# A change to a kernel

A Trainium2 kernel in Tile for eight cores. Each change is traced through the code before it is run; then its result is given, and at the end why.

## The inputs

From the reference program:

~~~python
kernel_name = 'mk_adj_preln_d4_adj_128_4bd874'
~~~

The reference program's inputs, by name, type and shape, before any split over the cores:

~~~text
x: bfloat16 [32, 512, 128]
adj: bfloat16 [512, 512]
L0_gnn_W: bfloat16 [2, 128, 128]
L0_gnn_e: bfloat16 [1, 256]
L0_gnn_bias: bfloat16 [128]
L1_gnn_Theta1: bfloat16 [640, 128]
L1_gnn_bias: bfloat16 [128]
L2_gnn_psi_w: bfloat16 [128, 128]
L2_gnn_psi_b: bfloat16 [128]
L2_gnn_phi1_w: bfloat16 [256, 128]
L2_gnn_phi1_b: bfloat16 [128]
L2_gnn_phi2_w: bfloat16 [128, 128]
L2_gnn_phi2_b: bfloat16 [128]
L3_gnn_q: bfloat16 [128, 128]
L3_gnn_k: bfloat16 [128, 128]
L3_gnn_v: bfloat16 [128, 128]
~~~

## The kernel

This version passes the check below.

~~~python
from contextlib import ExitStack
import concourse.bass as bass
import concourse.tile as tile
from concourse import mybir
from concourse.libnrt import PhysicalAddress, get_dma_mask_from_physical, logical_to_physical_core_id
BF = mybir.dt.bfloat16
F32 = mybir.dt.float32
I32 = mybir.dt.int32
ALU = mybir.AluOpType
ACT = mybir.ActivationFunctionType
AX = mybir.AxisListType
ENG = mybir.EngineType
NB = 4
NT = 4
P = 128
N = 512
EPS = 1e-5
BIG = float(2 ** 53)
ORDER = """
W2_0:-:A:- m0:-:V:- W2_1:-:V:- m1:-:V:- W2_3:-:A:- m2:-:V:- W2_2:-:A:- m3:-:V:- pc:0:P:1 em:-:V:- exc:-:V:-
pc:1:P:2 gva:-:G:- mq3:-:V:- mq2:-:A:- tot:-:P:3 mq1:-:V:- fill:18:P:4 th5:-:V:- hr:0:V:- mq0:-:A:- Wd:-:G:-
Hs1:-:G:- Hs4:-:V:- sq0:1:A:- Hs2:-:V:- pc:2:P:4 Hs3:-:V:- phwd:0:P:5 sq0:0:A:- Hs0:-:V:- phw1:0:P:6 rowc:-:V:-
pv0:1:P:7 RT2:-:G:- fill:3:P:0 sq0:2:A:- pv0:0:P:0 pc:3:P:3 RT0:-:V:- RT1:-:G:- lv0:1:A:- lv0:0:A:- hr:2:V:-
pv0:2:P:1 sq0:3:A:- ms0_0:-:P:7 ms1_0:-:P:0 rs0:1:G:- RT3:-:V:- hr:3:A:- ms0_1:-:P:- gvb:-:V:- ms0_2:-:P:-
lv0:2:V:- RTB:-:V:- hr:1:A:- psl:-:P:4 gvc:-:V:- ms0_3:-:P:- rs0:0:G:- pV0:-:P:1 tgt:-:V:- sc0:-:V:- bf:-:G:-
DW:-:G:- pV1:-:P:3 hwd:0:A:- mx0:-:V:- C0:-:V:- rs0:2:G:- phwd:2:P:2 Ee0:-:A:- pS0a:-:P:4 mx1:-:V:- pms:-:A:-
pS1a:-:P:5 hw1:0:V:- phwd:3:P:7 Ee1:-:A:- Tq:-:G:- ptr:-:P:1 ed:-:V:- hwd:2:A:- tot1:-:V:- phwd:1:P:6 tot2:-:V:-
pb:-:P:3 ms1_1:-:P:- rec:-:V:- hwd:1:V:- ms1_2:-:P:- eek:-:A:- ms1_3:-:P:- phi2c:-:G:- wk:-:V:- phw1:3:P:2
b2c:-:V:- sc1:-:V:- pS3a:-:P:6 Rw0:-:A:- phw1:1:P:3 Rw1:-:A:- pS0b:-:P:- pS3b:-:P:- hw1:1:A:- C1:-:V:-
pS1b:-:P:- pS2a:-:P:1 pS2b:-:P:- pS0c:-:P:- pS2c:-:P:- ST0:-:V:- pS1c:-:P:- ST2:-:A:- pS3c:-:P:- pv0:3:P:0
ST1:-:V:- phw1:2:P:3 Db0:-:G:- S0:1:P:4 ST3:-:V:- S0:0:P:1 Db2:-:G:- S1:0:P:- Db1:-:G:- S1:1:P:- lv0:3:V:-
hw1:2:V:- S2:1:P:- Db3:-:G:- S3:1:P:- rs0:3:G:- S2:0:P:- Sd:1:P:- S3:0:P:- xb:1:V:- S0:2:P:5 S1:2:P:- hwd:3:A:-
Sd:0:P:- hw1:3:V:- jm:1:P:- qkT0:-:P:6 S2:2:P:- xb:0:V:- sqa:1:A:- S0:3:P:0 S1:3:P:- qkT:-:V:- pva:1:P:3
hra:1:V:- jm:0:P:- lva:1:A:- S2:3:P:- sqa:0:A:- S3:3:P:- rsa:1:G:- Sd:3:P:- hra:0:A:- M0:-:P:2 S3:2:P:- xb:3:V:-
Sd:2:P:- pva:0:P:7 pba:1:P:6 M:-:V:- jm:3:P:- lva:0:V:- ha:1:V:- fill:7:P:3 rsa:0:G:- sqa:3:A:- xb:2:V:-
pz:1:P:3 pq0:1:P:2 z:1:A:- hra:3:V:- pva:3:P:7 pba:0:P:6 jm:2:P:- lva:3:V:- ha:0:V:- pq1:1:P:- hra:2:A:-
rsa:3:G:- sqa:2:A:- pr0:1:P:3 q:1:V:- pz:0:P:7 pba:3:P:6 z:0:V:- pva:2:P:2 pr1:1:P:- lva:2:V:- ha:3:V:-
rsa:2:G:- pq0:0:P:7 r1:1:A:- pq1:0:P:- open:-:G:- xr:1:G:- pba:2:P:2 q:0:A:- pr0:0:P:6 ha:2:V:- cen:1:P:-
pz:3:P:3 sqb:1:A:- pr1:0:P:- z:3:A:- hrb:1:V:- pvb:1:P:7 pq0:3:P:2 r1:0:V:- lvb:1:A:- pq1:3:P:- rsb:1:G:-
cen:0:P:- q:3:A:- xr:0:G:- pz:2:P:3 pr0:3:P:7 hrb:0:A:- z:2:V:- pq0:2:P:6 pbb:1:P:2 sqb:0:A:- pr1:3:P:- hb:1:V:-
pvb:0:P:3 pf:1:P:2 r1:3:A:- lvb:0:V:- pq1:2:P:- f:1:V:- rsb:0:G:- py:1:P:3 xr:3:G:- q:2:V:- ps0:1:P:7 y:1:A:-
pr0:2:P:2 cen:3:P:- pbb:0:P:6 sqb:3:A:- ps1:1:P:- hb:0:V:- hrb:3:A:- pf:0:P:3 r2:1:A:- pvb:3:P:6 pr1:2:P:-
lvb:3:V:- f:0:A:- rsb:3:G:- phi2:1:P:- r1:2:V:- py:0:P:6 sqc:1:A:- px:1:P:7 y:0:A:- cen:2:P:- xr:2:G:- xt:1:V:-
pbb:3:P:3 hrc:1:A:- pvc:1:P:2 ps0:0:P:6 lvc:1:V:- hb:3:V:- ps1:0:P:- sqb:2:A:- rsc:1:G:- hrb:2:V:- pf:3:P:7
r2:0:A:- pvb:2:P:2 pbc:1:P:4 lvb:2:V:- fill:3:P:3 f:3:A:- hc:1:V:- rsb:2:G:- px:0:P:3 phi2:0:P:- xt:0:V:-
pg:1:P:2 sqc:0:A:- py:3:P:6 ps0:3:P:7 g:1:V:- hrc:0:A:- pbb:2:P:4 pvc:0:P:3 y:3:V:- sc00:1:P:2 lvc:0:A:-
sc01:1:P:1 rsc:0:G:- hb:2:V:- th00:1:A:- sc10:1:P:3 ps1:3:P:- th01:1:A:- th10:1:A:- pf:2:P:6 ex0:1:A:- r2:3:V:-
pbc:0:P:2 pu:1:P:4 sc11:1:P:1 hc:0:V:- f:2:A:- phi2:3:P:- mu0:1:G:- px:3:P:3 hv:1:V:- sqc:3:A:- py:2:P:7
xt:3:V:- pg:0:P:2 th11:1:A:- pvc:3:P:6 pu:0:P:4 g:0:A:- lvc:3:V:- y:2:V:- ps0:2:P:1 ex1:1:A:- sc11:0:P:3
hrc:3:V:- rsc:3:G:- sc10:0:P:6 U0:1:P:2 hv:0:V:- th10:0:A:- sc01:0:P:7 mu1:1:G:- th11:0:A:- ot0:1:V:- sc00:0:P:0
pbc:3:P:6 th01:0:A:- ps1:2:P:- hc:3:V:- th00:0:A:- ex1:0:A:- pu:3:P:4 r2:2:V:- pg:3:P:3 U1:1:P:2 ex0:0:A:-
g:3:V:- mu1:0:G:- phi2:2:P:- px:2:P:7 ot1:1:V:- send:1:G:- sqc:2:A:- sc10:3:P:6 xt:2:V:- sc11:3:P:0 hrc:2:A:-
pvc:2:P:1 sc00:3:P:3 mu0:0:V:- th10:3:A:- sc01:3:P:2 fill:1:P:7 lvc:2:A:- U1:0:P:7 hv:3:V:- th01:3:A:- rsc:2:G:-
U0:0:P:5 th00:3:A:- ot1:0:V:- fill:7:P:6 th11:3:A:- ot0:0:V:- send:0:G:- ex0:3:A:- pbc:2:P:6 fill:14:P:1
hc:2:V:- ex1:3:A:- mu0:3:V:- pg:2:P:1 pu:2:P:2 g:2:A:- U0:3:P:4 mu1:3:V:- hv:2:A:- sc00:2:P:3 ot0:3:V:-
sc10:2:P:7 th00:2:A:- U1:3:P:0 th10:2:A:- sc11:2:P:5 ot1:3:V:- send:3:G:- sc01:2:P:6 th11:2:A:- fill:41:P:1
th01:2:A:- ex1:2:A:- ex0:2:A:- mu1:2:V:- U1:2:P:1 mu0:2:V:- fill:4:P:2 ot1:2:V:- sendh1:2:G:- U0:2:P:2 ot0:2:V:-
sendh0:2:G:-
""".split()
def input_shard_spec():
    return {"x": (("core_a", "core_b", "hbm"), None, None)}
def kernel(tc, ins, outs):
    nc = tc.nc
    out = outs[0]
    groups = [list(range(8))]
    PE, V, S, G = nc.tensor, nc.vector, nc.scalar, nc.gpsimd
    def mm(o, l, r, start=False, stop=True):
        return PE.matmul(o, l, r, start=start, stop=stop, skip_group_check=True)
    with (
        tc.tile_pool(name="const", bufs=1) as cp,
        tc.tile_pool(name="banks", bufs=1, space=bass.MemoryType.PSUM) as pp,
    ):
        def ct(shape, dt, name):
            return cp.tile(shape, dt, name=name)
        nc.scalar.preload_act_table_set("exp_and_others")
        adj = ct([P, NT, N], BF, "adj")
        adj_src = ins["adj"][:, :].rearrange("(p t) j -> p t j", t=NT)
        xT = ct([P, NB, N], BF, "xT")
        adjT = ct([P, NT, N], BF, "adjT")
        e_row, e_col = ct([1, 256], BF, "e_row"), ct([P, 2], BF, "e_col")
        W, Th = ct([P, 2, P], BF, "W"), ct([P, 5, P], BF, "Th")
        nc.sync.dma_start(out=adj[:, 0:2, :], in_=adj_src[:, 0:2, :])
        nc.scalar.dma_start(out=adj[:, 2:4, :], in_=adj_src[:, 2:4, :])
        nc.scalar.dma_start(out=e_row[:], in_=ins["L0_gnn_e"][:, :])
        nc.scalar.dma_start(out=e_col[:], in_=ins["L0_gnn_e"][0, :].rearrange("(k p) -> p k", p=P))
        for b in range(NB):
            nc.sync.dma_start_transpose(out=xT[:, b:b + 1, :], in_=ins["x"][b, :, :])
            if b == 1:
                nc.sync.dma_start(out=W[:], in_=ins["L0_gnn_W"][:, :, :].rearrange("k f g -> f k g"))
        vecs = ct([P, 5], BF, "vecs")
        for i, n in enumerate(("L1_gnn_bias", "L2_gnn_psi_b", "L2_gnn_phi1_b", "L2_gnn_phi2_b", "L0_gnn_bias")):
            nc.sync.dma_start(out=vecs[:, i:i + 1], in_=ins[n][:].unsqueeze(1))
        psi = ct([P, P], BF, "psi")
        nc.sync.dma_start(out=psi[:], in_=ins["L2_gnn_psi_w"][:, :])
        phi2 = ct([P, P], BF, "phi2")
        nc.sync.dma_start(out=phi2[:], in_=ins["L2_gnn_phi2_w"][:, :])
        phi1 = ct([P, 2, P], BF, "phi1")
        nc.sync.dma_start(out=phi1[:], in_=ins["L2_gnn_phi1_w"][:, :].rearrange("(k f) g -> f k g", f=P))
        nc.sync.dma_start(out=Th[:], in_=ins["L1_gnn_Theta1"][:, :].rearrange("(m f) g -> f m g", f=P))
        qkv = ct([P, 3, P], BF, "qkv")
        for i, n in enumerate(("L3_gnn_q", "L3_gnn_k", "L3_gnn_v")):
            nc.sync.dma_start(out=qkv[:, i, :], in_=ins[n][:, :])
        b2b = ct([P, P], BF, "b2b")
        nc.sync.dma_start(out=b2b[:], in_=ins["L2_gnn_phi2_b"][:].unsqueeze(0).to_broadcast([P, P]))
        def halves(t):
            return t[:].rearrange("p a n -> p (a n)").rearrange("p (i t n) -> p i t n", i=2, t=NT)
        for t in range(NT):
            nc.sync.dma_start_transpose(out=halves(adjT)[:, t // 2, :, (t % 2) * P:(t % 2 + 1) * P],
                                        in_=ins["adj"][t::NT, :])
        onesb = ct([P, N], BF, "onesb")
        V.memset(onesb[:], 1.0)
        onesf = ct([P, P], F32, "onesf")
        V.memset(onesf[:], 1.0)
        iok_i = ct([P, 256], I32, "iok_i")
        G.iota(iok_i[:], pattern=[[1, 256]], base=0, channel_multiplier=0)
        tri = ct([P, P], F32, "tri")
        G.affine_select(out=tri[:], in_=onesf[:], compare_op=ALU.is_gt, fill=0.0, base=0,
                        pattern=[[1, P]], channel_multiplier=-1)
        ident = ct([P, P], BF, "ident")
        G.affine_select(out=ident[:], in_=onesb[:, :P], compare_op=ALU.is_equal, fill=0.0, base=0,
                        pattern=[[-1, P]], channel_multiplier=1)
        iok = ct([P, 256], BF, "iok")
        G.tensor_copy(iok[:], iok_i[:])
        jm = ct([P, P], BF, "jm")
        V.memset(jm[:], -1.0 / P)
        jp = ct([P, P], BF, "jp")
        V.memset(jp[:], 1.0 / P)
        cen = ct([P, P], BF, "cen")
        G.tensor_tensor(out=cen[:], in0=ident[:], in1=jm[:], op=ALU.add)
        iop_i = ct([P, 2], I32, "iop_i")
        G.iota(iop_i[:], pattern=[[P, 2]], base=1, channel_multiplier=1)
        iop = ct([P, 2], F32, "iop")
        G.tensor_copy(iop[:], iop_i[:])
        capc = ct([P, 2], F32, "capc")
        G.memset(capc[:], 1.0e6)
        G.affine_select(out=capc[:, 1:2], in_=capc[:, 1:2], compare_op=ALU.not_equal, fill=-1.0, base=-(P - 1),
                        pattern=[[0, 1]], channel_multiplier=1)
        bigr = ct([1, P], BF, "bigr")
        V.memset(bigr[:], -BIG)
        epst = ct([P, 1], F32, "epst")
        V.memset(epst[:], EPS)
        mhalf = ct([P, NT], F32, "mhalf")
        V.memset(mhalf[:], -0.5)
        exc = ct([P, 5], F32, "exc")
        V.memset(exc[:, 0:1], 0.0)
        hv = [ct([P, NT, P + 1], BF, f"hv{b}") for b in range(NB)]
        for b in range(NB):
            G.memset(hv[b][:, :, P:P + 1], 1.0)
        warm = pp.tile([P, N], F32, name="k0")
        for i in range(8):
            mm(warm[:], onesb[:, 0:P], onesb[:], start=True)
        def bt(shape, dt, name):
            return [ct(shape, dt, f"{name}{b}") for b in range(NB)]
        R = {}
        h_, sq, lv, rs0 = bt([P, N], BF, "h"), bt([P, N], BF, "sq"), bt([P, NT], F32, "lv"), bt([P, NT], F32, "rs0")
        rs_ = bt([P, NT], BF, "rs")
        qf, zz = bt([P, NT, P], BF, "qf"), bt([P, NT, P], BF, "zz")
        hw1, hwd = bt([P, NT, P], BF, "hw1"), bt([P, NT, P], BF, "hwd")
        xb, r1, xr, r2 = (bt([P, N], BF, n) for n in ("xb", "r1", "xr", "r2"))
        xt, th, ex, ot = bt([P, NT, P], F32, "xt"), bt([P, NT, N], F32, "th"), bt([P, NT, N], BF, "ex"), bt([P, NT, P], BF, "ot")
        every = bt([P, 7, NT * P], BF, "every")
        rin, hr = bt([P, NT], F32, "rin"), bt([P, N], BF, "hr")
        mq, m = ex[0], ex[1]
        RT, RTB = (ex[2][:, 2 * i:2 * i + 2, :].rearrange("p a (c k) -> p (a c) k", k=256) for i in range(2))
        C, Rw = (ex[3][:, 2 * i:2 * i + 2, :] for i in range(2))
        sc = [th[0][:, 2 + i, :] for i in range(2)]
        Ee = th[1][:, 2, :].rearrange("p (k c) -> p k c", k=2)
        Hs = th[2][:, 2:4, :].rearrange("p a c -> p (a c)").bitcast(BF)[:, 0:1280].rearrange("p (t k) -> p t k", t=5)
        W2, ST = (ct([P, NT, N], BF, n) for n in ("W2", "ST"))
        Db, DW = (ct([P, NT, P], BF, n) for n in ("Db", "DW"))
        cnt, rc_, em, val = (ct([P, NT], F32, n) for n in ("cnt", "rc_", "em", "val"))
        th5, xs, rowc = ct([P, 5], F32, "th5"), ct([P, NT], F32, "xs"), ct([P, NT, 3], BF, "rowc")
        tgt, ext, cap, nmx, ed, sm, eek, tot, wk = (
            ct([P, 2], F32, n) for n in ("tgt", "ext", "cap", "nmx", "ed", "sm", "eek", "tot", "wk"))
        Wd, phi2c, M = (ct([P, P], BF, n) for n in ("Wd", "phi2c", "M"))
        b2c, pm = (ct([P, 1], F32, n) for n in ("b2c", "pm"))
        scr = ct([P, P], F32, "scr")
        Tq, t24 = ct([P, 3, P], BF, "Tq"), ct([P, P], F32, "t24")
        bf = ct([P, 5], F32, "bf")
        qkT = ct([P, 2 * P], BF, "qkT")
        B = {}
        def flat(t):
            return t[:].rearrange("p t f -> p (t f)")
        def bank(o, b, k, name=None):
            B[name or o, b] = pp.tile([P, N], F32, name=f"k{k}")
            return B[name or o, b]
        def evac(e, out, in_, bias=None, relu=False):
            if e is S:
                if bias is None:
                    S.activation(out, in_, ACT.Relu if relu else ACT.Copy)
                else:
                    S.activation(out, in_, ACT.Relu if relu else ACT.Identity, bias=bias)
            elif relu:
                if bias is None:
                    V.tensor_scalar(out=out, in0=in_, scalar1=0.0, scalar2=None, op0=ALU.max)
                else:
                    V.tensor_scalar(out=out, in0=in_, scalar1=bias, scalar2=0.0, op0=ALU.add, op1=ALU.max)
            elif bias is not None:
                V.tensor_scalar(out=out, in0=in_, scalar1=bias, scalar2=None, op0=ALU.add)
            else:
                V.tensor_copy(out, in_)
        def tok(o, lhs, w, start=True):
            for t in range(NT):
                mm(o[:, t * P:(t + 1) * P], lhs[:, t::NT], w, start=(start and t == 0))
        steps = {}
        def step(*names):
            def reg(f):
                for i, n in enumerate(names):
                    steps[n] = (f, i)
                return f
            return reg
        @step("m0", "m1", "m2", "m3")
        def _(e, b, k, t):
            e.tensor_scalar(out=m[:, t, :], in0=adj[:, t, :], scalar1=0.0, scalar2=0.0,
                            op0=ALU.is_gt, op1=ALU.add, accum_out=cnt[:, t:t + 1])
        @step("exc")
        def _(e, b, k, i):
            e.tensor_tensor_scan(out=exc[:, 1:5], data0=onesf[:, 0:NT], data1=cnt[:], initial=0.0,
                                 op0=ALU.mult, op1=ALU.add)
        @step("tot")
        def _(e, b, k, i):
            mm(bank("pst", b, k)[:, 0:5], tri[:], exc[:, 4:5].to_broadcast([P, 5]), start=True)
        @step("th5")
        def _(e, b, k, i):
            e.tensor_tensor(out=th5[:], in0=B["pst", b][:, 0:5], in1=exc[:], op=ALU.add)
        @step("Hs0", "Hs1", "Hs2", "Hs3", "Hs4")
        def _(e, b, k, t):
            if t < NT:
                e.tensor_scalar(out=Hs[:, t, :], in0=iok[:], scalar1=th5[:, t:t + 1], scalar2=None, op0=ALU.is_ge)
            else:
                e.tensor_scalar(out=Hs[:, t, :], in0=iok[:], scalar1=th5[:, t:t + 1], scalar2=-1.0,
                                op0=ALU.is_ge, op1=ALU.mult)
        @step("RT0", "RT1", "RT2", "RT3")
        def _(e, b, k, t):
            e.tensor_tensor(out=RT[:, t, :], in0=Hs[:, t, :], in1=Hs[:, t + 1, :],
                            op=ALU.subtract if t < NT - 1 else ALU.add)
        @step(*[f"ms{kt}_{t}" for kt in range(2) for t in range(NT)])
        def _(e, b, k, i):
            kt, t = divmod(i, NT)
            if t == 0:
                bank(f"ms{kt}", b, k)
            mm(B[f"ms{kt}", b][:], RT[:, t, kt * P:(kt + 1) * P], m[:, t, :], start=(t == 0), stop=(t == NT - 1))
        @step("RTB")
        def _(e, b, k, i):
            if e is S:
                S.activation(RTB, RT, ACT.Copy, scale=BIG)
            else:
                e.tensor_scalar(out=RTB, in0=RT, scalar1=BIG, scalar2=None, op0=ALU.mult)
        @step("rowc")
        def _(e, b, k, i):
            e.tensor_scalar(out=rowc[:, :, 0], in0=th5[:, 0:NT], scalar1=255.0, scalar2=None, op0=ALU.min)
            e.tensor_scalar(out=xs[:], in0=th5[:, 1:5], scalar1=-256.0, scalar2=0.0, op0=ALU.add, op1=ALU.max)
            e.tensor_scalar(out=rowc[:, :, 1], in0=xs[:], scalar1=256.0, scalar2=None, op0=ALU.min)
            e.tensor_scalar(out=xs[:], in0=xs[:], scalar1=-256.0, scalar2=0.0, op0=ALU.add, op1=ALU.max)
            e.tensor_scalar(out=rowc[:, :, 2], in0=xs[:], scalar1=256.0, scalar2=None, op0=ALU.min)
        @step("psl")
        def _(e, b, k, i):
            o = bank("psl", b, k)
            for kt in range(2):
                for t in range(NT):
                    mm(o[:, kt * 4:kt * 4 + 3], RT[:, t, kt * P:(kt + 1) * P], rowc[:, t, :],
                       start=(kt == 0 and t == 0), stop=(kt == 1 and t == NT - 1))
        @step("tgt")
        def _(e, b, k, i):
            o = B["psl", b][:, 0:8].rearrange("p (k c) -> p k c", c=4)
            e.tensor_tensor(out=tgt[:], in0=iop[:], in1=o[:, :, 0], op=ALU.subtract)
            e.tensor_reduce(out=ext[:], in_=o[:, :, 1:3], axis=AX.X, op=ALU.add)
            e.tensor_tensor(out=cap[:], in0=tgt[:], in1=capc[:], op=ALU.add)
        @step("pV0", "pV1")
        def _(e, b, k, kt):
            o = bank(f"pV{kt}", b, k)[:, 0:256]
            for t in range(NT):
                mm(o, RT[:, t, kt * P:(kt + 1) * P], RTB[:, t, :], start=(t == 0), stop=False)
            mm(o, onesb[0:1, 0:P], bigr[:, 0:1].to_broadcast([1, 256]), stop=False)
            mm(o, onesb[0:1, 0:P], e_row[:])
        @step("mx0", "mx1")
        def _(e, b, k, kt):
            e.tensor_reduce(out=nmx[:, kt:kt + 1], in_=B[f"pV{kt}", b][:, 0:256], axis=AX.X, op=ALU.max, negate=True)
        @step("Ee0", "Ee1")
        def _(e, b, k, kt):
            e.activation(Ee[:, kt, :], B[f"pV{kt}", b][:, 0:256], ACT.Exp, bias=nmx[:, kt:kt + 1],
                         accum_out=sm[:, kt:kt + 1])
        @step("ed")
        def _(e, b, k, i):
            e.tensor_tensor(out=ed[:], in0=e_col[:], in1=nmx[:], op=ALU.add)
            e.tensor_scalar(out=ed[:], in0=ed[:], scalar1=0.0, scalar2=None, op0=ALU.min)
        @step("eek")
        def _(e, b, k, i):
            e.activation(eek[:], ed[:], ACT.Exp)
        @step("sc0", "sc1")
        def _(e, b, k, kt):
            c = cap[:, 1:2] if kt else capc[:, 0:1]
            e.tensor_tensor_scan(out=sc[kt], data0=c.to_broadcast([P, N]), data1=B[f"ms{kt}", b][:],
                                 initial=0.0, op0=ALU.min, op1=ALU.add)
        @step("C0", "C1")
        def _(e, b, k, kt):
            e.scalar_tensor_tensor(out=C[:, kt, :], in0=sc[kt], scalar=tgt[:, kt:kt + 1], in1=B[f"ms{kt}", b][:],
                                   op0=ALU.is_equal, op1=ALU.mult)
        @step("tot1")
        def _(e, b, k, i):
            e.tensor_tensor(out=tot[:], in0=ext[:], in1=Ee[:, :, 255], op=ALU.mult)
        @step("tot2")
        def _(e, b, k, i):
            e.tensor_tensor(out=tot[:], in0=tot[:], in1=sm[:], op=ALU.add)
        @step("rec")
        def _(e, b, k, i):
            e.reciprocal(wk[:], tot[:])
        @step("wk")
        def _(e, b, k, i):
            e.tensor_tensor(out=wk[:], in0=wk[:], in1=eek[:], op=ALU.mult)
        @step("ptr")
        def _(e, b, k, i):
            o = bank("ptr", b, k)[:].bitcast(BF)
            for kt in range(2):
                for t in range(NT):
                    PE.transpose(o[:, kt * N + t * P:kt * N + (t + 1) * P], RT[:, t, kt * P:(kt + 1) * P], ident[:])
        @step("Rw0", "Rw1")
        def _(e, b, k, kt):
            src = B["ptr", b][:].bitcast(BF)[:, kt * N:(kt + 1) * N]
            if e is S:
                S.activation(Rw[:, kt, :], src, ACT.Copy, scale=wk[:, kt:kt + 1])
            else:
                V.tensor_scalar(out=Rw[:, kt, :], in0=src, scalar1=wk[:, kt:kt + 1], scalar2=None, op0=ALU.mult)
        @step("gva")
        def _(e, b, k, i):
            e.tensor_scalar(out=rc_[:], in0=cnt[:], scalar1=1.0, scalar2=None, op0=ALU.max)
        @step("gvb")
        def _(e, b, k, i):
            e.reciprocal(rc_[:], rc_[:])
        @step("gvc")
        def _(e, b, k, i):
            e.scalar_tensor_tensor(out=val[:], in0=th5[:, 0:NT], scalar=256.0, in1=rc_[:], op0=ALU.is_ge, op1=ALU.mult)
            e.scalar_tensor_tensor(out=val[:], in0=cnt[:], scalar=0.0, in1=val[:], op0=ALU.is_equal, op1=ALU.max)
        @step("em")
        def _(e, b, k, i):
            e.tensor_scalar(out=em[:], in0=cnt[:], scalar1=0.0, scalar2=1.0 / N, op0=ALU.is_equal, op1=ALU.mult)
        @step("DW")
        def _(e, b, k, i):
            e.tensor_tensor(out=DW[:], in0=ident[:].unsqueeze(1).to_broadcast([P, NT, P]),
                            in1=val[:].unsqueeze(2).to_broadcast([P, NT, P]), op=ALU.mult)
        @step("mq0", "mq1", "mq2", "mq3")
        def _(e, b, k, t):
            if e is S:
                S.activation(mq[:, t, :], m[:, t, :], ACT.Identity, bias=em[:, t:t + 1])
            else:
                e.tensor_scalar(out=mq[:, t, :], in0=m[:, t, :], scalar1=em[:, t:t + 1], scalar2=None, op0=ALU.add)
        @step("pS0a", "pS1a", "pS2a", "pS3a")
        def _(e, b, k, j):
            o = bank(f"pS{j}", b, k)
            for t in range(NT):
                mm(o[:, t * P:(t + 1) * P], mq[:, t, j::NT], DW[:, t, :], start=(t == 0), stop=False)
        @step(*[f"pS{j}{c}" for c in "bc" for j in range(NT)])
        def _(e, b, k, i):
            kt, j = divmod(i, NT)
            mm(B[f"pS{j}", b][:], C[:, kt, j::NT], Rw[:, kt, :], stop=(kt == 1))
        @step("ST0", "ST1", "ST2", "ST3")
        def _(e, b, k, j):
            evac(e, ST[:, j, :], B[f"pS{j}", b][:])
        @step("Db0", "Db1", "Db2", "Db3")
        def _(e, b, k, j):
            e.tensor_tensor(out=Db[:, j, :], in0=ST[:, j, j * P:(j + 1) * P], in1=ident[:], op=ALU.mult)
        @step("Wd")
        def _(e, b, k, i):
            e.tensor_tensor(out=Wd[:], in0=W[:, 0, :], in1=W[:, 1, :], op=ALU.subtract)
        @step("Tq")
        def _(e, b, k, i):
            e.tensor_tensor(out=t24[:], in0=Th[:, 2, :], in1=Th[:, 4, :], op=ALU.add)
            e.tensor_tensor(out=Tq[:, 0, :], in0=t24[:], in1=t24[:], op=ALU.add)
            e.tensor_tensor(out=Tq[:, 1, :], in0=Th[:, 1, :], in1=Th[:, 3, :], op=ALU.add)
            e.tensor_tensor(out=Tq[:, 2, :], in0=Th[:, 0, :], in1=t24[:], op=ALU.subtract)
        @step("bf")
        def _(e, b, k, i):
            e.tensor_copy(bf[:], vecs[:])
        @step("pb")
        def _(e, b, k, i):
            mm(bank("pb", b, k)[:, 0:1], cen[:], vecs[:, 3:4], start=True)
        @step("b2c")
        def _(e, b, k, i):
            e.tensor_copy(b2c[:], B["pb", b][:, 0:1])
        @step("pms")
        def _(e, b, k, i):
            e.activation(scr[:], phi2[:], ACT.Copy, scale=1.0 / P, accum_out=pm[:])
        @step("phi2c")
        def _(e, b, k, i):
            e.tensor_scalar(out=phi2c[:], in0=phi2[:], scalar1=pm[:], scalar2=None, op0=ALU.subtract)
        @step("W2_0", "W2_1", "W2_2", "W2_3")
        def _(e, b, k, t):
            if e is S:
                S.activation(W2[:, t, :], adj[:, t, :], ACT.Square)
            else:
                e.tensor_tensor(out=W2[:, t, :], in0=adj[:, t, :], in1=adj[:, t, :], op=ALU.mult)
        @step("qkT0")
        def _(e, b, k, i):
            o = bank("qk", b, k)[:].bitcast(BF)
            PE.transpose(o[:, 0:P], qkv[:, 0, :], ident[:])
            PE.transpose(o[:, P:2 * P], qkv[:, 1, :], ident[:])
        @step("qkT")
        def _(e, b, k, i):
            evac(e, qkT[:], B["qk", b][:].bitcast(BF)[:, 0:2 * P])
        @step("M0")
        def _(e, b, k, i):
            mm(bank("M0", b, k)[:, 0:P], qkT[:, 0:P], qkT[:, P:2 * P], start=True)
        @step("M")
        def _(e, b, k, i):
            evac(e, M[:], B["M0", b][:, 0:P])
        @step("pc")
        def _(e, b, k, i):
            mm(bank("pc", b, k)[:], cen[:], xT[:, b, :], start=True)
        @step("sq0")
        def _(e, b, k, i):
            e.activation(sq[b][:], B["pc", b][:], ACT.Square)
        @step("hr")
        def _(e, b, k, i):
            evac(e, h_[b][:], B["pc", b][:], relu=True)
        @step("pv0", "pva", "pvb", "pvc")
        def _(e, b, k, i):
            o = bank(f"pv{'0abc'[i]}", b, k)
            for t in range(NT):
                mm(o[:, t:t + 1], sq[b][:, t::NT], jp[:, 0:1], start=(t == 0))
        @step("lv0", "lva", "lvb", "lvc")
        def _(e, b, k, i):
            src = B[f"pv{'0abc'[i]}", b][:, 0:NT]
            if e is S:
                S.activation(lv[b][:], src, ACT.Identity, bias=epst[:])
            else:
                V.tensor_scalar(out=lv[b][:], in0=src, scalar1=EPS, scalar2=None, op0=ALU.add)
        @step("rs0", "rsa", "rsb", "rsc")
        def _(e, b, k, i):
            e.tensor_tensor(out=(rs_[b] if i else rs0[b])[:], in0=lv[b][:], in1=mhalf[:], op=ALU.pow)
        @step("phw1", "phwd")
        def _(e, b, k, i):
            tok(bank(("phw1", "phwd")[i], b, k), h_[b], Wd[:] if i else W[:, 1, :])
        @step("hw1", "hwd")
        def _(e, b, k, i):
            src = B[("phw1", "phwd")[i], b]
            dst = (hw1, hwd)[i][b]
            if e is S:
                for t in range(NT):
                    S.activation(dst[:, t, :], src[:, t * P:(t + 1) * P], ACT.Copy, scale=rs0[b][:, t:t + 1])
            else:
                V.tensor_tensor(out=dst[:], in0=src[:].rearrange("p (t f) -> p t f", t=NT),
                                in1=rs0[b][:].unsqueeze(2).to_broadcast([P, NT, P]), op=ALU.mult)
        @step("S0", "S1", "S2", "S3")
        def _(e, b, k, j):
            if j == 0:
                R[b] = bank("R", b, k)
            mm(R[b][:].rearrange("f (p t) -> f t p", t=NT), hw1[b][:, j, :],
               ST[:, j, :].rearrange("j (t p) -> j t p", t=NT), start=(j == 0), stop=False)
        @step("Sd")
        def _(e, b, k, i):
            for t in range(NT):
                mm(R[b][:, t::NT], hwd[b][:, t, :], Db[:, t, :], stop=False)
        @step("xb")
        def _(e, b, k, i):
            e.scalar_tensor_tensor(out=xb[b][:], in0=R[b][:], scalar=bf[:, 4:5], in1=xT[:, b, :], op0=ALU.add, op1=ALU.add)
        @step("jm")
        def _(e, b, k, i):
            mm(R[b][:], cen[:], xb[b][:], start=True, stop=False)
        @step("sqa", "sqb", "sqc")
        def _(e, b, k, i):
            if i < 2:
                e.activation(sq[b][:], R[b][:], ACT.Square)
            else:
                e.activation(sq[b][:], R[b][:], ACT.Square, bias=b2c[:])
        @step("pba", "pbb", "pbc")
        def _(e, b, k, i):
            o = bank(f"pb{'abc'[i]}", b, k)
            for t in range(NT):
                mm(o[:, t::NT], rs_[b][:, t:t + 1].to_broadcast([P, P]), ident[:], start=(t == 0))
        @step("hra", "hrb", "hrc")
        def _(e, b, k, i):
            evac(e, hr[b][:], R[b][:], relu=True, bias=b2c[:] if i == 2 else None)
        @step("ha", "hb", "hc")
        def _(e, b, k, i):
            e.tensor_tensor(out=h_[b][:], in0=hr[b][:], in1=B[f"pb{'abc'[i]}", b][:], op=ALU.mult)
        @step("pz")
        def _(e, b, k, i):
            tok(bank("pz", b, k), h_[b], Tq[:, 0, :])
        @step("z")
        def _(e, b, k, i):
            evac(e, flat(zz[b]), B["pz", b][:])
        @step("pq0")
        def _(e, b, k, i):
            tok(bank("pq", b, k), h_[b], Tq[:, 1, :])
        @step("pq1")
        def _(e, b, k, i):
            for w in range(NT):
                for t in range(NT):
                    mm(B["pq", b][:, w * P:(w + 1) * P], adj[:, t, w::NT], zz[b][:, t, :])
        @step("q")
        def _(e, b, k, i):
            evac(e, flat(qf[b]), B["pq", b][:])
        @step("pr0")
        def _(e, b, k, i):
            mm(bank("pr", b, k)[:], Tq[:, 2, :], h_[b][:], start=True)
        @step("pr1")
        def _(e, b, k, i):
            for t in range(NT):
                mm(B["pr", b][:], qf[b][:, t, :], adj[:, t, :])
        @step("r1")
        def _(e, b, k, i):
            evac(e, r1[b][:], B["pr", b][:], bias=bf[:, 0:1], relu=True)
        @step("cen")
        def _(e, b, k, i):
            mm(R[b][:], cen[:], r1[b][:], stop=False)
        @step("xr")
        def _(e, b, k, i):
            e.tensor_tensor(out=xr[b][:], in0=xb[b][:], in1=r1[b][:], op=ALU.add)
        @step("pf")
        def _(e, b, k, i):
            mm(bank("pf", b, k)[:], psi[:], h_[b][:], start=True)
        @step("f")
        def _(e, b, k, i):
            evac(e, flat(qf[b]), B["pf", b][:], bias=bf[:, 1:2], relu=True)
        @step("py")
        def _(e, b, k, i):
            tok(bank("py", b, k), flat(qf[b]), phi1[:, 0, :])
        @step("y")
        def _(e, b, k, i):
            evac(e, flat(zz[b]), B["py", b][:])
        @step("ps0")
        def _(e, b, k, i):
            mm(bank("ps", b, k)[:], phi1[:, 1, :], h_[b][:], start=True)
        @step("ps1")
        def _(e, b, k, i):
            for t in range(NT):
                mm(B["ps", b][:], zz[b][:, t, :], W2[:, t, :])
        @step("r2")
        def _(e, b, k, i):
            evac(e, r2[b][:], B["ps", b][:], bias=bf[:, 2:3], relu=True)
        @step("phi2")
        def _(e, b, k, i):
            mm(R[b][:], phi2c[:], r2[b][:])
        @step("pg")
        def _(e, b, k, i):
            mm(bank("pg", b, k)[:], M[:], h_[b][:], start=True)
        @step("g")
        def _(e, b, k, i):
            evac(e, flat(qf[b]), B["pg", b][:])
        @step("pu")
        def _(e, b, k, i):
            o = bank("pu", b, k)
            for t in range(NT):
                mm(o[:, t * P:(t + 1) * P], h_[b][:, t * P:(t + 1) * P], qkv[:, 2, :], start=(t == 0))
        @step("hv")
        def _(e, b, k, i):
            evac(e, hv[b][:, :, 0:P], B["pu", b][:].rearrange("p (t f) -> p t f", t=NT))
        @step("px")
        def _(e, b, k, i):
            px = bank("px", b, k)
            tok(px, xr[b], ident[:])
            tok(px, r2[b], phi2[:], start=False)
        @step("xt")
        def _(e, b, k, i):
            e.tensor_tensor(out=xt[b][:], in0=B["px", b][:].rearrange("p (t f) -> p t f", t=NT),
                            in1=b2b[:].unsqueeze(1).to_broadcast([P, NT, P]), op=ALU.add)
        @step("sc00", "sc01", "sc10", "sc11")
        def _(e, b, k, iu):
            i, u = divmod(iu, 2)
            o = bank(f"sc{i}{u}", b, k)
            g = flat(qf[b]).rearrange("f (p t) -> f t p", t=NT)[:, 2 * i:2 * i + 2, :]
            for t in range(2):
                mm(o[:, t * 256:(t + 1) * 256].rearrange("m (t p) -> m t p", t=2), h_[b][:, (2 * u + t) * P:(2 * u + t + 1) * P], g,
                   start=(t == 0))
        @step("th00", "th01", "th10", "th11")
        def _(e, b, k, iu):
            i, u = divmod(iu, 2)
            e.activation(halves(th[b])[:, i, 2 * u:2 * u + 2, :], B[f"sc{i}{u}", b][:].rearrange("m (t n) -> m t n", t=2),
                         ACT.Tanh, scale=1.0 / (8.0 * (P ** 0.5)))
        @step("ex0", "ex1")
        def _(e, b, k, i):
            e.activation(halves(ex[b])[:, i, :, :], halves(th[b])[:, i, :, :], ACT.Exp, scale=8.0)
        @step("mu0", "mu1")
        def _(e, b, k, i):
            e.tensor_tensor(out=halves(ex[b])[:, i, :, :], in0=halves(ex[b])[:, i, :, :], in1=halves(adjT)[:, i, :, :],
                            op=ALU.mult)
        @step("U0", "U1")
        def _(e, b, k, i):
            pu = bank(f"U{i}", b, k)
            for n2 in range(2):
                for t in range(NT):
                    mm(pu[:, n2 * 256:n2 * 256 + P + 1], halves(ex[b])[:, i, t, n2 * P:(n2 + 1) * P], hv[b][:, t, :],
                       start=(t == 0 and n2 == 0), stop=(t == NT - 1))
        @step("ot0", "ot1")
        def _(e, b, k, i):
            pu = B[f"U{i}", b]
            e.reciprocal(rin[b][:, 2 * i:2 * i + 2], pu[:].rearrange("p (n c) -> p n c", n=2)[:, :, P])
            for n2 in range(2):
                nt = i * 2 + n2
                e.scalar_tensor_tensor(out=ot[b][:, nt, :], in0=pu[:, n2 * 256:n2 * 256 + P],
                                       scalar=rin[b][:, nt:nt + 1], in1=xt[b][:, nt, :], op0=ALU.mult, op1=ALU.add)
        @step("sendh0", "sendh1", "send")
        def _(e, b, k, i):
            c = slice(0, NT) if i == 2 else slice(2 * i, 2 * i + 2)
            src = flat(ot[b]) if i == 2 else ot[b][:, c, :].rearrange("p t f -> p (t f)")
            w = slice(c.start * P, c.stop * P)
            sem = tcc.sems[len(sent)]
            arrivals = 0
            for r in range(1, 8):
                ps_, pd_ = (logical_to_physical_core_id(x, 0, trn_type="TRN2") for x in (r, 0))
                arrivals += bin(get_dma_mask_from_physical(ps_, pd_)).count("1")
            for arm in tc.SwitchCoreId([ENG.Pool, ENG.SP], n=256):
                me = arm.logical % 8
                root = PhysicalAddress.from_phys(
                    logical_to_physical_core_id(arm.logical - me, arm.node_id_4, trn_type="TRN2"))
                if me == 0:
                    if not sent:
                        tcc.wait_entry_barrier(synchronizes=[t[:] for t in every])
                    nc.sync.dma_start(out=out[b, :, :].rearrange("(p t) f -> p (t f)", t=NT)[:, w], in_=src)
                    tcc.wait_inc(sem, arrivals, acquire=[every[b][:, :, w]])
                    nc.sync.dma_start(
                        out=out.rearrange("(r b) (p t) f -> b p r (t f)", b=NB, t=NT)[b, :, 1:8, w],
                        in_=every[b][:, :, w])
                else:
                    tcc.remote_dma(every[b][:, me - 1, w], src, remote_sem=sem, pid=root.pnc,
                                   routing_id=root.rid,
                                   dma_engine_mask=get_dma_mask_from_physical(arm.pa.phys, root.phys))
            sent.append(b)
        sent = []
        engines = {"P": PE, "A": S, "V": V, "G": G}
        with ExitStack() as stack:
            stack.enter_context(tc.manual_schedule(engines={ENG.PE, ENG.Activation, ENG.DVE, ENG.Pool}))
            for entry in ORDER:
                name, b, e, k = entry.split(":")
                if name == "open":
                    tcc = stack.enter_context(
                        tc.collective(replica_groups=groups, shared_outs=[t[:] for t in every], sems=NB + 1))
                    continue
                if name == "fill":
                    w = pp.tile([P, N], F32, name=f"k{k}")
                    for c in range(0, int(b), N // P):
                        mm(w[:], onesb[:, 0:P], onesb[:], start=True) if int(b) - c >= N // P else mm(
                            w[:, 0:(int(b) - c) * P], onesb[:, 0:P], onesb[:, 0:(int(b) - c) * P], start=True)
                    continue
                b = None if b == "-" else int(b)
                f, i = steps[name]
                f(engines[e], b, None if k == "-" else int(k), i)
~~~

## The check

Each version is built for the chip and then run in the instruction-level simulator with its race detector on. The run must end, and the outputs must be finite and agree with the reference within bounds. A version can fail by a data race, a semaphore race, a deadlock, NaN or inf, wrong values, a read of memory that it has not written, or a refusal by the build. The simulator fills memory that was never written with NaN and refuses most reads of bytes that still belong to an earlier tile. Tile gives a tile its slot at its first write; tiles of one tag take their slots in the order in which the code first writes them, while other ready work may be reordered; a deadlock over slots is found when the kernel is built. The race detector takes semaphore waits and drains, with what follows from them, as order. Queue order serves between TensorE's matmuls and transposes, except in the row-tile case below; on another engine it does not order a compute instruction's write after an earlier compute instruction's read, whatever the distance. It also counts as data races, when nothing orders them, two engines on one PSUM bank and 32-partition quadrant, reads included; two matmuls from different row tiles of one tiling mode into one bank and quadrant; and two Pool instructions in which different Q7 cores both read or both write the same 16 partitions, the cores being counted from each operand's start partition. A wait on an engine's compute instruction covers its earlier compute instructions. Most reads of SBUF or PSUM bytes last written under another tensor's name are refused, padding included.

## Change 1, to the kernel above

~~~diff
--- before.py
+++ after.py
@@ -11,6 +11,7 @@
 AX = mybir.AxisListType
 ENG = mybir.EngineType
 NB = 4
+HALVED = 2
 NT = 4
 P = 128
 N = 512
@@ -54,8 +55,7 @@
 U0:0:P:5 th00:3:A:- ot1:0:V:- fill:7:P:6 th11:3:A:- ot0:0:V:- send:0:G:- ex0:3:A:- pbc:2:P:6 fill:14:P:1
 hc:2:V:- ex1:3:A:- mu0:3:V:- pg:2:P:1 pu:2:P:2 g:2:A:- U0:3:P:4 mu1:3:V:- hv:2:A:- sc00:2:P:3 ot0:3:V:-
 sc10:2:P:7 th00:2:A:- U1:3:P:0 th10:2:A:- sc11:2:P:5 ot1:3:V:- send:3:G:- sc01:2:P:6 th11:2:A:- fill:41:P:1
-th01:2:A:- ex1:2:A:- ex0:2:A:- mu1:2:V:- U1:2:P:1 mu0:2:V:- fill:4:P:2 ot1:2:V:- sendh1:2:G:- U0:2:P:2 ot0:2:V:-
-sendh0:2:G:-
+th01:2:A:- ex1:2:A:- ex0:2:A:- mu1:2:V:- U1:2:P:1 mu0:2:V:- fill:4:P:2 ot1:2:V:- U0:2:P:2 ot0:2:V:- send:2:G:-
 """.split()
 def input_shard_spec():
     return {"x": (("core_a", "core_b", "hbm"), None, None)}
@@ -157,8 +157,14 @@
         qf, zz = bt([P, NT, P], BF, "qf"), bt([P, NT, P], BF, "zz")
         hw1, hwd = bt([P, NT, P], BF, "hw1"), bt([P, NT, P], BF, "hwd")
         xb, r1, xr, r2 = (bt([P, N], BF, n) for n in ("xb", "r1", "xr", "r2"))
-        xt, th, ex, ot = bt([P, NT, P], F32, "xt"), bt([P, NT, N], F32, "th"), bt([P, NT, N], BF, "ex"), bt([P, NT, P], BF, "ot")
-        every = bt([P, 7, NT * P], BF, "every")
+        xt, th, ex = bt([P, NT, P], F32, "xt"), bt([P, NT, N], F32, "th"), bt([P, NT, N], BF, "ex")
+        sends = [x.split(":") for x in ORDER if x.startswith("send:")]
+        pieces = {}
+        for x in sends:
+            done = [int(y[2]) for y in ORDER if y[:2] == "ot" and y.split(":")[1] == x[1]]
+            pieces[int(x[1])] = [slice(2 * i, 2 * i + 2) for i in done] if len(pieces) >= NB - HALVED else [slice(0, NT)]
+        every = {(b, c.start): ct([P, 7, (c.stop - c.start) * P], BF, f"every{b}_{c.start}") for b in pieces for c in pieces[b]}
+        ot = {(b, c.start): ct([P, c.stop - c.start, P], BF, f"ot{b}_{c.start}") for b in pieces for c in pieces[b]}
         rin, hr = bt([P, NT], F32, "rin"), bt([P, N], BF, "hr")
         mq, m = ex[0], ex[1]
         RT, RTB = (ex[2][:, 2 * i:2 * i + 2, :].rearrange("p a (c k) -> p (a c) k", k=256) for i in range(2))
@@ -169,7 +175,7 @@
         W2, ST = (ct([P, NT, N], BF, n) for n in ("W2", "ST"))
         Db, DW = (ct([P, NT, P], BF, n) for n in ("Db", "DW"))
         cnt, rc_, em, val = (ct([P, NT], F32, n) for n in ("cnt", "rc_", "em", "val"))
-        th5, xs, rowc = ct([P, 5], F32, "th5"), ct([P, NT], F32, "xs"), ct([P, NT, 3], BF, "rowc")
+        th5, xs, xs2, rowc = ct([P, 5], F32, "th5"), ct([P, NT], F32, "xs"), ct([P, NT], F32, "xs2"), ct([P, NT, 3], BF, "rowc")
         tgt, ext, cap, nmx, ed, sm, eek, tot, wk = (
             ct([P, 2], F32, n) for n in ("tgt", "ext", "cap", "nmx", "ed", "sm", "eek", "tot", "wk"))
         Wd, phi2c, M = (ct([P, P], BF, n) for n in ("Wd", "phi2c", "M"))
@@ -248,11 +254,11 @@
                 e.tensor_scalar(out=RTB, in0=RT, scalar1=BIG, scalar2=None, op0=ALU.mult)
         @step("rowc")
         def _(e, b, k, i):
+            e.tensor_scalar(out=xs[:], in0=th5[:, 1:5], scalar1=-256.0, scalar2=0.0, op0=ALU.add, op1=ALU.max)
+            e.tensor_scalar(out=xs2[:], in0=th5[:, 1:5], scalar1=-512.0, scalar2=0.0, op0=ALU.add, op1=ALU.max)
             e.tensor_scalar(out=rowc[:, :, 0], in0=th5[:, 0:NT], scalar1=255.0, scalar2=None, op0=ALU.min)
-            e.tensor_scalar(out=xs[:], in0=th5[:, 1:5], scalar1=-256.0, scalar2=0.0, op0=ALU.add, op1=ALU.max)
             e.tensor_scalar(out=rowc[:, :, 1], in0=xs[:], scalar1=256.0, scalar2=None, op0=ALU.min)
-            e.tensor_scalar(out=xs[:], in0=xs[:], scalar1=-256.0, scalar2=0.0, op0=ALU.add, op1=ALU.max)
-            e.tensor_scalar(out=rowc[:, :, 2], in0=xs[:], scalar1=256.0, scalar2=None, op0=ALU.min)
+            e.tensor_scalar(out=rowc[:, :, 2], in0=xs2[:], scalar1=256.0, scalar2=None, op0=ALU.min)
         @step("psl")
         def _(e, b, k, i):
             o = bank("psl", b, k)
@@ -581,41 +587,47 @@
                 for t in range(NT):
                     mm(pu[:, n2 * 256:n2 * 256 + P + 1], halves(ex[b])[:, i, t, n2 * P:(n2 + 1) * P], hv[b][:, t, :],
                        start=(t == 0 and n2 == 0), stop=(t == NT - 1))
+        def ot_tile(b, nt):
+            c = [c for c in pieces[b] if c.start <= nt < c.stop][0]
+            return ot[b, c.start][:, nt - c.start, :]
         @step("ot0", "ot1")
         def _(e, b, k, i):
             pu = B[f"U{i}", b]
             e.reciprocal(rin[b][:, 2 * i:2 * i + 2], pu[:].rearrange("p (n c) -> p n c", n=2)[:, :, P])
             for n2 in range(2):
                 nt = i * 2 + n2
-                e.scalar_tensor_tensor(out=ot[b][:, nt, :], in0=pu[:, n2 * 256:n2 * 256 + P],
+                e.scalar_tensor_tensor(out=ot_tile(b, nt), in0=pu[:, n2 * 256:n2 * 256 + P],
                                        scalar=rin[b][:, nt:nt + 1], in1=xt[b][:, nt, :], op0=ALU.mult, op1=ALU.add)
-        @step("sendh0", "sendh1", "send")
-        def _(e, b, k, i):
-            c = slice(0, NT) if i == 2 else slice(2 * i, 2 * i + 2)
-            src = flat(ot[b]) if i == 2 else ot[b][:, c, :].rearrange("p t f -> p (t f)")
-            w = slice(c.start * P, c.stop * P)
-            sem = tcc.sems[len(sent)]
+        @step("send")
+        def _(e, b, k, i):
+            first = not sent
             arrivals = 0
             for r in range(1, 8):
                 ps_, pd_ = (logical_to_physical_core_id(x, 0, trn_type="TRN2") for x in (r, 0))
                 arrivals += bin(get_dma_mask_from_physical(ps_, pd_)).count("1")
+            sems = [tcc.sems[len(sent) + j] for j in range(len(pieces[b]))]
+            sent.extend(sems)
             for arm in tc.SwitchCoreId([ENG.Pool, ENG.SP], n=256):
                 me = arm.logical % 8
                 root = PhysicalAddress.from_phys(
                     logical_to_physical_core_id(arm.logical - me, arm.node_id_4, trn_type="TRN2"))
                 if me == 0:
-                    if not sent:
-                        tcc.wait_entry_barrier(synchronizes=[t[:] for t in every])
-                    nc.sync.dma_start(out=out[b, :, :].rearrange("(p t) f -> p (t f)", t=NT)[:, w], in_=src)
-                    tcc.wait_inc(sem, arrivals, acquire=[every[b][:, :, w]])
-                    nc.sync.dma_start(
-                        out=out.rearrange("(r b) (p t) f -> b p r (t f)", b=NB, t=NT)[b, :, 1:8, w],
-                        in_=every[b][:, :, w])
+                    if first:
+                        tcc.wait_entry_barrier(synchronizes=[t[:] for t in every.values()])
+                    for c in pieces[b]:
+                        nc.sync.dma_start(out=out[b, :, :].rearrange("(p t) f -> p (t f)", t=NT)[:, c.start * P:c.stop * P],
+                                          in_=flat(ot[b, c.start]))
+                    for c, sem in zip(pieces[b], sems):
+                        got = every[b, c.start][:]
+                        tcc.wait_inc(sem, arrivals, acquire=[got])
+                        nc.sync.dma_start(
+                            out=out.rearrange("(r b) (p t) f -> b p r (t f)", b=NB, t=NT)[b, :, 1:8, c.start * P:c.stop * P],
+                            in_=got)
                 else:
-                    tcc.remote_dma(every[b][:, me - 1, w], src, remote_sem=sem, pid=root.pnc,
-                                   routing_id=root.rid,
-                                   dma_engine_mask=get_dma_mask_from_physical(arm.pa.phys, root.phys))
-            sent.append(b)
+                    for c, sem in zip(pieces[b], sems):
+                        tcc.remote_dma(every[b, c.start][:, me - 1, :], flat(ot[b, c.start]), remote_sem=sem, pid=root.pnc,
+                                       routing_id=root.rid,
+                                       dma_engine_mask=get_dma_mask_from_physical(arm.pa.phys, root.phys))
         sent = []
         engines = {"P": PE, "A": S, "V": V, "G": G}
         with ExitStack() as stack:
@@ -624,7 +636,7 @@
                 name, b, e, k = entry.split(":")
                 if name == "open":
                     tcc = stack.enter_context(
-                        tc.collective(replica_groups=groups, shared_outs=[t[:] for t in every], sems=NB + 1))
+                        tc.collective(replica_groups=groups, shared_outs=[t[:] for t in every.values()], sems=len(every)))
                     continue
                 if name == "fill":
                     w = pp.tile([P, N], F32, name=f"k{k}")
~~~

### Trace

1. Hunks in order.
 - `HALVED = 2` is added.
 - ORDER loses `sendh1:2`/`sendh0:2` and gains `send:2` after `ot0:2`.
 - `every` and `ot` become dicts keyed `(b, c.start)`, built from `pieces`.
 - A new tile `xs2` [P,4] F32 is added.
 - `rowc` is reordered and uses `xs2`.
 - `ot_tile` picks the output tile.
 - The `send` step is rewritten with a list of sems, and loops over the pieces.
 - `tc.collective` takes `every.values()` and `sems=len(every)`.

2. `pieces` by hand. The entries that start with `send:` stand in ORDER as b = 1, 0, 3, 2. The value is evaluated before the key is stored, so `len(pieces)` reads 0, 1, 2, 3 against `NB - HALVED` = 2.
 - b=1 and b=0 get `[slice(0,4)]`.
 - For b=3 the entries with `y[:2] == "ot"` are `ot0:3`, then `ot1:3`. `y[2]` gives '0','1', so the pieces are `[0:2, 2:4]`.
 - For b=2 `ot1:2` comes first, so they are `[2:4, 0:2]`.
 - Does `tot:-:P:3` match? It starts with "to", so it does not.
 - Six keys result: (1,0), (0,0), (3,0), (3,2), (2,2), (2,0).

3. Space and names. `every` was 4 × 7×512×2 = 28672 B per partition. It is now 2×7168 + 4×3584 = 28672 B. `ot` was 4×1024 B, and is now 2×1024 + 4×512 = 4096 B. `xs2` adds 16 B, padded to 32. The growth is negligible. Names such as `every3_2`, `ot2_0` and `xs2` repeat no existing tile name, so with `bufs=1` no slot is shared with another tile.

4. `rowc` values. Before, the second `xs` was max(max(t−256,0)−256, 0). For t=300 that is max(44−256,0)=0, and the new `xs2` = max(300−512,0)=0. For t=700 the old is 444−256=188 and the new is 188. For t=100 both are 0. The counts are small integers, exact in fp32, so column 2 is unchanged. Column 1 still reads `xs` = max(t−256,0).

5. `rowc` ordering. Does moving the writes leave a read of `xs` or `xs2` too early? Both are whole-tile writes on VectorE, traced before their readers. The Trainium skill warns that a same-engine read-after-write on VectorE needs a wait, and Tile traces that dependency from tile access history and emits it. The in-place update, a write of `xs` after the read for column 1, is gone, so one write-after-read fewer exists. `th5` is read only after step `th5` wrote it. The operands are SBUF fp32 in and bf16 out, as before.

6. `ot` writers. For b=1, i=1, n2=0: nt=2, `c`=0:4, and the write is `ot[1,0][:,2,:]`. For b=3, i=1, n2=1: nt=3, `c`=2:4, and the write is `ot[3,2][:,1,:]`. For b=2, i=0, n2=0: nt=0, `c`=0:2, and the write is `ot[2,0][:,0,:]`. Each tile is fully written by `ot0`/`ot1` before the matching `send` entry: `send:3` follows `ot1:3`, and `send:2` now follows `ot0:2`. No reader of the old `ot[b]` remains.

7. Semaphore indices. `sems = [tcc.sems[len(sent) + j] ...]` is formed before `sent.extend(sems)`. For b=1, `len(sent)`=0 gives index 0. For b=0, index 1. For b=3, 2 and 3. For b=2, 4 and 5. `sems=len(every)`=6, so the last index is in range and no index repeats. Could one wait be met by another piece's increments? Each piece has its own semaphore, so no.

8. Arrivals. `arrivals` sums the mask bits for cores 1..7 toward core 0. Each non-root core issues exactly one `remote_dma` per piece, with the mask for its own pair, onto that piece's sem. For b=3 the root waits `arrivals` on sem 2 and again on sem 3, and each gets seven DMAs. The count per sem is what a half send of b=2 used before. The body of `remote_dma` is not printed.

9. Does `first` survive the early `extend`? It is captured as `first = not sent` above it, so it is True only for b=1. The root therefore still traces `wait_entry_barrier` once, over all six tiles, in the first send and ahead of every `wait_inc`.

10. Shapes. For b=2, piece 2:4: `got` is [P,7,256], and the output view `[b, :, 1:8, 256:512]` is [P,7,256]. The remote destination `every[2,2][:, me-1, :]` is [P,256], and `flat(ot[2,2])` is [P,256]. The index `me-1` runs 0..6. The root's own DMA writes columns 256:512 of `out[2]` from [P,256]. For whole batches the width is 512. All agree.

11. Coverage and overlap in DRAM. Columns 0:256 and 256:512 of each halved batch are written by separate DMAs, and the root's rows are r=0 while the gathered ones are r=1..7. The ranges are disjoint and cover the output.

12. Could the root's order make a cycle? Its arm issues the local stores of both halves, then wait, store, wait, store. The stores need only the root's own `ot`. The waits need the peers' sends, whose data comes from the peers' own `ot` writes. Sends are traced 1, 0, 3, 2 on every core, and the halves in the same list order. Nothing printed makes a peer's later send depend on the root's store. `every` tiles are never reused, so no slot is awaited.

13. Removed waits. Dropping `sendh1` before `U0:2` only delays the first half of batch 2; `U0:2` and `ot0:2` did not consume anything from it. The gathered store reads `got`, exactly the tile passed in `acquire`, so it is ordered after the arrivals.

14. Python scope. `pieces`, `every` and `ot` are kernel locals, used by closures after definition. The loop name `x` is shadowed harmlessly by the generator in `send`. `step("send")` still unpacks `(f, i)`.

15. Weighing. No fault was met. The riskiest new access is the read of `got` for the two halves within one send, and it is closed by `tcc.wait_inc(sem, arrivals, acquire=[got])` with a separate sem per piece. The remaining doubt lies in unprinted collective code handling six shared tiles and two remote DMAs per arm. The version is expected to pass.

Verdict before the run: it passes the check (chance of passing: 88 in 100).

### Result

The version passed the check.

## Why change 1 passed

A near version read memory that it had not written, or went out of bounds:

~~~text
concourse.bass_interp.WorkerFailure: Worker process crashed during simulation: 2 (exit code 1), 3 (exit code 1), 4 (exit code 1), 5 (exit code 1), 8 (exit code 1)
Worker 2 raised RuntimeError: Attempt to read data for sbuf tensor ot2_0_266 (id: 113) accessed memory that's uninitialized
(The other workers' errors are in this exception's `raised`, and on stderr.)
~~~

From that version to this one:

~~~diff
--- before.py
+++ after.py
@@ -56,6 +56,5 @@
 hc:2:V:- ex1:3:A:- mu0:3:V:- pg:2:P:1 pu:2:P:2 g:2:A:- U0:3:P:4 mu1:3:V:- hv:2:A:- sc00:2:P:3 ot0:3:V:-
 sc10:2:P:7 th00:2:A:- U1:3:P:0 th10:2:A:- sc11:2:P:5 ot1:3:V:- send:3:G:- sc01:2:P:6 th11:2:A:- fill:41:P:1
-th01:2:A:- ex1:2:A:- ex0:2:A:- mu1:2:V:- U1:2:P:1 mu0:2:V:- fill:4:P:2 ot1:2:V:- sendh1:2:G:- U0:2:P:2 ot0:2:V:-
-sendh0:2:G:-
+th01:2:A:- ex1:2:A:- ex0:2:A:- mu1:2:V:- U1:2:P:1 mu0:2:V:- fill:4:P:2 ot1:2:V:- U0:2:P:2 ot0:2:V:- send:2:G:-
 """.split()
 def input_shard_spec():
@@ -160,8 +159,9 @@
         xb, r1, xr, r2 = (bt([P, N], BF, n) for n in ("xb", "r1", "xr", "r2"))
         xt, th, ex = bt([P, NT, P], F32, "xt"), bt([P, NT, N], F32, "th"), bt([P, NT, N], BF, "ex")
-        sends = [x.split(":") for x in ORDER if x.startswith("send")]
+        sends = [x.split(":") for x in ORDER if x.startswith("send:")]
         pieces = {}
         for x in sends:
-            pieces[int(x[1])] = [slice(0, 2), slice(2, NT)] if len(pieces) >= NB - HALVED else [slice(0, NT)]
+            done = [int(y[2]) for y in ORDER if y[:2] == "ot" and y.split(":")[1] == x[1]]
+            pieces[int(x[1])] = [slice(2 * i, 2 * i + 2) for i in done] if len(pieces) >= NB - HALVED else [slice(0, NT)]
         every = {(b, c.start): ct([P, 7, (c.stop - c.start) * P], BF, f"every{b}_{c.start}") for b in pieces for c in pieces[b]}
         ot = {(b, c.start): ct([P, c.stop - c.start, P], BF, f"ot{b}_{c.start}") for b in pieces for c in pieces[b]}
@@ -599,5 +599,5 @@
                 e.scalar_tensor_tensor(out=ot_tile(b, nt), in0=pu[:, n2 * 256:n2 * 256 + P],
                                        scalar=rin[b][:, nt:nt + 1], in1=xt[b][:, nt, :], op0=ALU.mult, op1=ALU.add)
-        @step("send", "sendh1")
+        @step("send")
         def _(e, b, k, i):
             first = not sent
@@ -639,6 +639,4 @@
                         tc.collective(replica_groups=groups, shared_outs=[t[:] for t in every.values()], sems=len(every)))
                     continue
-                if name == "sendh0":
-                    continue
                 if name == "fill":
                     w = pp.tile([P, N], F32, name=f"k{k}")
~~~

The easiest thing to break was the moment at which batch 2 is sent. One call of `send` walks every entry of `pieces[b]`: each arm reads both `flat(ot[b, c.start])` tiles, for batch 2 `ot[2, 2]` and `ot[2, 0]`. Both must therefore be written before that call.

ORDER now ends `ot1:2:V:- U0:2:P:2 ot0:2:V:- send:2:G:-`. `ot1:2` fills the tile that starts at 2 and `ot0:2` the tile that starts at 0, and the call comes after both. Tile takes dependencies from the order in which accesses are recorded, so the reads wait for those writes.

The near version shows what that placement prevents. It registered `@step("send", "sendh1")` and kept `sendh1:2` between `ot1:2` and `U0:2`, while `sendh0` merely did `continue`. So the whole of batch 2 was sent at `sendh1`, before `ot0:2`. With the read recorded first, nothing had written that tile, and the message names `ot2_0`. Which reader worker 2 hit is not printed; likely its `remote_dma`.

The rule, that a version can fail by a read of memory that it has not written, is the check's.

The gathered side holds too: six tiles, six semaphores (`sems=len(every)`), and each `got` stands in its own `acquire=[got]`, so the root's store of it waits for that count.

On a chip. No chip run of this version is shown, and a pass in the simulator leaves that open.

The trace in hindsight. No step that the verdict rests on is false; step 5's "bf16 out" holds only for the `rowc` writes, since `xs` and `xs2` are F32. Step 6 decided it: it placed `send:2` after `ot0:2` and showed each `ot` tile fully written before its send, which is exactly what the near version lacked. Step 15 ranked the read of `got` as the riskiest access, whereas the near run failed on the source tile `ot2_0`; step 6 had closed that place.

Steps 8 and 15 left the collective's unprinted code open. The pass settles, for the simulator, that six shared tiles, six semaphores and two remote DMAs per arm run without a race or a hang. Step 12's "wait, store, wait, store" is loose: the `wait_inc` used here itself executes nothing and holds no engine; in the root's arm it is the store of `got` that waits for the count. Its conclusion that no cycle arises stands.

To carry over. When separate half-sends are merged into one step that loops over all pieces, check that its place in the order list comes after the last writer of every piece's source tile, not only of the piece that the old entry sent.
